# A change to a kernel

A Trainium2 kernel in raw Bass. Each change is traced through the code before it is run; then its result is given, and at the end why.

## The inputs

From the reference program:

~~~python
kernel_name = 'mk_seq_postln_d1_jaxref_r4_4f130a'
~~~

The reference program's inputs, by name, type and shape:

~~~text
L0_attn_x: float32 [4, 512, 1024]
L0_attn_wq: float32 [1024, 1024]
L0_attn_wk: float32 [1024, 256]
L0_attn_wv: float32 [1024, 256]
L0_attn_wo: float32 [1024, 1024]
L0_ffn_gate_t: int32 [3584, 1024]
L0_ffn_up_t: int32 [3584, 1024]
L0_ffn_down_t: int32 [1024, 3584]
L0_ffn_gate_s: float32 [3584]
L0_ffn_up_s: float32 [3584]
L0_ffn_down_s: float32 [1024]
~~~

## The kernel

This version passes the check below. Parts that the changes do not touch are left out, as marked.

~~~python
import collections
import itertools
from contextlib import ExitStack
import numpy as np
import concourse.bass as bass
from concourse import mybir
from concourse.alu_op_type import AluOpType as ALU
F32, F16, BF16, I32 = mybir.dt.float32, mybir.dt.float16, mybir.dt.bfloat16, mybir.dt.int32
ACT = mybir.ActivationFunctionType
P = 128
B, S, D = 4, 512, 1024
NH, NKV, HD = 32, 8, 32
REP = NH // NKV
FF = 3584
KD = D // P
NT = S // P
TILES = B * NT
HALF = 512
UH = 8
UNITS = NH // UH
NU = B * UNITS
UG = UH // REP
FC = FF // P
# ... lines 24 to 38 left out
ROW_HEADS = (4, 2, 1, 1)
ROW_USES = [(i, h) for i in range(NT) for h in range(0, UH, ROW_HEADS[i])]
OUT_SLOTS = (4, 5, 7, 8, 9, 11, 12, 13, 14, 14, 15, 15)
NROW = len(ROW_USES)
KEY_HEADS = (1, 1, 2, 4)
KEY_USES = [(G, j, h) for G in range(UG) for j in reversed(range(NT)) for h in range(0, REP, KEY_HEADS[j])]
NKEY = len(KEY_USES)
# ... lines 46 to 52 stand in the diff
NNAT = 2
FIRST = (("x", 0, 0), ("wq", 0, 0), ("wq", 0, 1), ("wkv", 0, 0), ("wkv", 0, 1), ("wkv", 0, 2), ("wkv", 0, 3), ("x", 0, 1), ("x", 0, 2), ("x", 0, 3), ("wq", 1, 0), ("wq", 1, 1))
NFIRST = len(FIRST)
PE, SC, VE, PO, SY = "PE", "ACT", "DVE", "POOL", "SP"
PASSES = 2
PT = TILES // PASSES
PAIRS = PT // 2
NF = FC // 2
ROUNDS = PASSES * NF
USES = 2 * ROUNDS
ND = 6
PLAIN = 2 * (ND - 1)
DOWN_ROUNDS = [list(range(p * NF + 2 * d, p * NF + (2 * d + 2 if d < ND - 1 else NF))) for p in range(PASSES) for d in range(ND)]
DOWN_OF = {r: q for q, rounds in enumerate(DOWN_ROUNDS) for r in rounds}
A_FORMS = {"A11": 0, "A12": 1, "S3": 2, "A22": 3, "S1": 4, "S2": 5, "S4": 6}
B_FORMS = {"B11": 0, "B21": 1, "T1": 2, "T2": 3, "B22": 4, "T3": 5, "T4": 6}
PRODUCTS = [("P", False, "A11", "B11"), ("Y", False, "A12", "B21"), ("Z", False, "S1", "T1"), ("P", True, "S2", "T2"),
            ("Z", True, "S4", "B22"), ("P", True, "S3", "T3"), ("P", True, "A22", "T4")]
NPR = len(PRODUCTS)
def bank_set(use):
    return use % 2 if use > 3 else 0
PRODUCT_ORDER = [(use, i) for use in range(USES) for i in range(NPR)]
for use in range(4, USES - 1):
    if use != 2 * NF - 1:
        at = PRODUCT_ORDER.index((use, NPR - 1))
        PRODUCT_ORDER[at:at + 2] = reversed(PRODUCT_ORDER[at:at + 2])
PRODUCT_N = {which: n + 1 for n, which in enumerate(PRODUCT_ORDER)}
BLOCKS = [(0, 0), (0, 1), (1, 1), (1, 0)]
DOWN_PRODUCTS = [(False, "A11", "B11", (0, 0)), (False, "S1", "T1", (1, 1)), (True, "S2", "T2", (0, 1)), (True, "S4", "B22", (0, 1)),
                 (True, "S3", "T3", (1, 1)), (False, "A12", "B21", (0, 0)), (True, "A22", "T4", (1, 0))]
DOWN_B = {"B11": 0, "T3": 1, "B21": 2, "B22": 3, "T1": 4, "T2": 5, "T4": 6}
DOWN_MADE = ["T1", "T3", "T2", "T4"]
# ... lines 85 to 99 stand in the diff
    return 2 * pair + odd, half
def down_before(q, m):
    earlier = [w for w in DOWNS[:DOWN_N[q, m]] if w[0] // ND == q // ND and down_block(*w) == down_block(q, m)]
    return earlier[-1] if earlier else None
DOWN_BEFORE = {which: down_before(*which) for which in DOWNS}
DOWN_LAST = {q: (q, m) for q, m in DOWNS}
def done_with(q, i):
# ... lines 107 to 113 stand in the diff
class Waits:
    def __init__(self, engine):
        self.engine, self.passed = engine, {}
    def wait_ge(self, sem, n):
        if n > self.passed.get(id(sem), 0):
            self.passed[id(sem)] = n
            self.engine.wait_ge(sem, n)
class Plan:
    def __init__(self):
        self.pieces, self.order, self.norms = {}, {e: [] for e in (PE, SC, VE, PO, SY)}, []
    def put(self, engine, rank, us, *name, after=(), takes=None, frees=None, lands=HOP, moves=0.0):
        assert name not in self.pieces, name
        self.pieces[name] = (engine, rank, us, after, takes, frees, lands, moves)
    def close(self):
        left, then = {}, collections.defaultdict(list)
# ... lines 129 to 133 left out
        may = {name: 0.0 for name in self.pieces}
# ... lines 135 to 141 left out
        for _ in self.pieces:
# ... lines 143 to 158 left out
            _, _, us, _, takes, frees, lands, moves = self.pieces[name]
# ... lines 160 to 177 left out
    def nth(self, engine, *kinds):
        chosen = [(k, w) for k, w in self.order[engine] if k in kinds]
        return {(k, *w): i + 1 for i, (k, w) in enumerate(chosen)}
def attention_plan(plan):
    put = plan.put
# ... lines 183 to 195 left out
    for n, (what, b, j) in enumerate(loads):
        at = ranks[what, b, j]
        before = n - 2 if n >= NFIRST + 2 else NFIRST - 1 if what == "wo" else -1
# ... lines 199 to 212 left out
        at = len(items) // 2
# ... lines 214 to 225 left out
    for n, (at, long, (what, w, t)) in enumerate(groups):
# ... lines 227 to 247 left out
        one = ("k" if what == "kv" else "q", w, t)
# ... lines 249 to 257 left out
        old = w - QS if one[0] == "q" else UNITS * (w - 1) - 1
        put(SY, end + 4, .4, "stack", *one, moves=TURN_MOVES, after=[("nat_lo", *one)] + (
            [("score_k", old, *KEY_USES[-1])] if old >= 0 else []))
    for u in range(NU):
        b, _ = units(u)
        at = SLOT * (u - 1) - 10.0
        for n, (i, h) in enumerate(ROW_USES):
            before = [("row_max", u, *ROW_USES[n - 2])] if n > 1 else [("row_max", u - 1, *ROW_USES[n - 2])] if u else []
            cols = ROW_HEADS[i] * (i + 2) * P
# ... lines 267 to 278 left out
    for m, (u, G, j, h) in enumerate(keys):
        b, _ = units(u)
        q = u * UG + G
        last, old = divmod(q - 1, UG), divmod(q - 2, UG)
        at = SLOT * (u + (m % NKEY) / NKEY)
        cols = KEY_HEADS[j] * (S - j * P)
        one = (u, G, j, h)
# ... lines 286 to 308 left out
    put = plan.put
# ... lines 310 to 319 left out
    for form in MADE[2:] if odd else MADE[:2]:
        n = MADE.index(form)
        at = end + 7 + 2 * n
        before = (pair, MADE[n - 1]) if n else (pair - 1, MADE[-1])
# ... lines 324 to 328 left out
                "T1": [("norm", tile), ("x1_lo", pair, "B21")], "T3": [("x1_form", pair, "T1"), ("x1_store", tile)],
# ... lines 330 to 336 left out
    put = plan.put
# ... lines 338 to 343 left out
def ffn_plan(plan):
    put = plan.put
    one = 8 * .216
    start = SLOT * NU + 6.0
    outputs = [("proj", "out", TILES - 1, 1, KD - 1)]
    over = outputs + [("xF_store", p, MADE[-1]) for p in range(TILES // 2)] + [("x1_store", t) for t in range(TILES)]
    scores = [("score_k", NU - 1, *KEY_USES[-1])]
    attention = [("pv", NU - 1, UG - 1, 0), ("sums", NU - 1, UG - 1)]
    clock, use_at, down_at = start, {}, {}
    left = list(DOWNS)
    for n in range(ROUNDS):
# ... lines 355 to 364 stand in the diff
    def ended(use, i):
        return ("product", use // 2, use % 2, i)
    for use in range(USES):
        n, w = divmod(use, 2)
        at = use_at[use]
# ... lines 370 to 376 stand in the diff
            if i == 0 and old is not None:
                after.append(("hidden" if old % 2 else "silu", old // 2, 3))
            elif i == 1 and old is not None:
                after.append(("copy", *divmod(old, 2), 0))
            elif i == 2 and old is not None:
                after.append(("sum", *divmod(old, 2), 1))
# ... lines 383 to 385 left out
        old = [[], [], []]
# ... lines 387 to 411 left out
        at = {form: use_at[use] + (2.8, 7.4, 8.4, 10)[k] * one + .8 for k, form in enumerate(HID_PLAIN)}
        at.update(S3=at["A21"] + 1.5, S1=at["A22"] + 1.5, S2=at["A22"] + 3, S4=at["A12"] + 1.5)
        forms, old = hid_forms(n), room_after(n)
        room = [("down", *DOWN_LAST[old])] if old is not None else []
        room += ([("acc", *DOWN_LAST[old])] if n >= NF else []) + (outputs if n > 1 else [])
        for f, form in enumerate(forms):
            k = HID_PLAIN.index(form) if form in HID_PLAIN else None
            before = [("hid_lo", n, forms[f - 1])] if f else []
            if form in HID_MADE:
                made = {"S3": [("hidden", n, 1)], "S1": [("hidden", n, 2), ("hid_form", n, "S3")], "S2": [("hid_form", n, "S1")],
                        "S4": [("hid_form", n, "S2"), ("hidden", n, 3), ("hid_lo", n, "S3")]}[form]
                put(PO, at[form] - 1.4, 1.35, "hid_form", n, form, after=made)
            put(SC, at[form], .65, "hid_hi", n, form, after=[("hidden", n, k) if k is not None else ("hid_form", n, form)] + room + (
                [("hid_hi", n, forms[f - 1])] if f else []))
            put(VE, at[form] + .7, .75, "hid_lo", n, form, after=[("hid_hi", n, form)] + before)
    for d, (q, m) in enumerate(DOWNS):
        at = down_at[q, m]
# ... lines 429 to 453 stand in the diff
            normed(plan, TILES + tile, [("acc", q, m)], at + one + 1)
# ... lines 455 to 486 stand in the diff
        put(SY, at, .4, "xF_load", p, form, pair, moves=TURN_MOVES, after=[
            ("xF_store", p * PAIRS + pair, form), ("proj", "q", NU - 1, NT - 1, KD - 1)] + (
            [ended(2 * NF - 1, i)] if p else []) + ([("xF_load", *FORM_LOADS[m - FLIGHT])] if m >= FLIGHT else []))
def block_kernel(nc, xT, x, wq, wkv, wo, gateT, upT, downT, gate_s, up_s, down_s,
# ... lines 491 to 496 stand in the diff
    plan.put(PO, SLOT, 3.0, "bound", 0, 0, after=[("bound", 0)])
    plan.put(VE, SLOT, .8, "bound", 1, after=[("bound", 0, 0)])
    attention_plan(plan)
# ... lines 500 to 502 left out
    with ctx:
        def sem(name):
            return ctx.enter_context(nc.semaphore(name))
        def sb(where, name, shape, dt):
            return where.enter_context(nc.sbuf_tensor(name, [P, *shape], dt))
        bank = [ctx.enter_context(nc.psum_tensor(f"bank{i}", [P, HALF], F32)) for i in range(8)]
# ... lines 509 to 550 left out
        BB = ctx.enter_context(ExitStack())
        xF = sb(BB, "x1_forms", [PAIRS, NPR, KD * P], F16)
        gate_t = sb(BB, "gate_blocks", [4, HALF], F32)
        w_form = sb(BB, "weight_forms", [4, NPR, HALF], F16)
        w_page = [sb(BB, f"w_page{i}", [D], F32) for i in range(3)]
        up_t = sb(BB, "up_blocks", [3, HALF], F32)
        ring = [sb(BB, f"down_forms{i}", [3 * NPR * HALF], F16) for i in range(3)]
        hid_f = [r[:, 0:2 * NPR * HALF].rearrange("p (f a c) -> p f a c", f=NPR, a=2) for r in ring]
# ... lines 559 to 567 stand in the diff
        s_const, s_scale, s_set = sem("const_dma"), sem("scale_dma"), sem("const_set")
        s_first = [sem(f"first_page_dma{i}") for i in range(NFIRST)]
        s_page = [sem(f"page_dma{i}") for i in range(2)]
        s_hi, s_lo = sem("split_hi"), sem("split_lo")
        s_proj, s_proj_taken, s_v = sem("projected"), sem("projection_taken"), sem("v_copied")
        s_rot, s_add, s_nhi, s_nlo = sem("rotated"), sem("rope_added"), sem("nat_hi"), sem("nat_lo")
        s_stack = [sem(f"stack_dma{i}") for i in range(NNAT)]
        s_sq, s_max, s_part, s_mtr, s_mcopy = (
            sem("score_q"), sem("row_max"), sem("max_part"), sem("max_tr"), sem("max_copied"))
        s_mrow = [sem(f"max_row_dma{n}") for n in range(MROWS)]
        s_sk, s_exp, s_caus, s_pv = sem("score_k"), sem("exp"), sem("causal"), sem("pv")
        s_pre, s_sums = sem("presum"), sem("sums")
        s_scale_att, s_ahi, s_alo = sem("att_scaled"), sem("att_hi"), sem("att_lo")
        s_att = [sem(f"att_store_dma{i}") for i in range(2)]
        s_att_in = sem("att_load_dma")
        s_row = [sem(f"row_load_dma{i}") for i in range(2)]
        s_res, s_stat, s_newton, s_norm = sem("residual"), sem("norm_stat"), sem("newton"), sem("normed")
        s_x1 = [sem(f"x1_store_dma{i}") for i in range(2)]
        s_x1hi, s_x1lo = sem("x1_hi"), sem("x1_lo")
        s_x1f, s_xF = sem("x1_form"), sem("x1_form_store_dma")
        s_xF_in = [[sem(f"x1_form{i}_load_dma{pair}") for pair in range(PAIRS)] for i in range(NPR)]
        s_wpage = [sem(f"w_page_dma{i}") for i in range(3)]
# ... lines 590 to 595 stand in the diff
        s_last, s_half, s_out = sem("last_added"), sem("half_stats"), sem("out_dma")
        proj = [w for k, w in plan.order[PE] if k == "proj" and w[3] == KD - 1]
        proj_n = {w[:3]: n for n, w in enumerate(proj)}
        taken = plan.nth(VE, "rotate", "residual")
        row_n = {w: n for n, (k, w) in enumerate([p for p in plan.order[PE] if p[0] == "score_q"])}
        rot_n = {w: n for n, (k, w) in enumerate([p for p in plan.order[VE] if p[0] == "rotate"])}
        for engine, kind in ((PO, "rope_add"), (SC, "nat_hi"), (VE, "nat_lo"), (SY, "stack")):
# ... lines 603 to 605 left out
        for engine, kind in ((SC, "split_hi"), (VE, "split_lo")):
# ... lines 607 to 610 left out
        cast_n = plan.nth(SC, "w_cast")
# ... lines 612 to 615 left out
        for engine, kind in ((VE, "x1_lo"), (SY, "xF_store")):
# ... lines 617 to 623 left out
        def x1_form_of(pair, form):
            even, odd = row_of(2 * pair), row_of(2 * pair + 1)
            left, right = slice(0, HALF), slice(HALF, D)
# ... lines 627 to 644 left out
        def source_of(what, b, j):
            if what == "wkv":
                return wkv[j]
            if what == "wo":
                return wo[:, j:j + 1, :]
            return (xT if what == "x" else wq)[b, j]
# ... lines 651 to 663 stand in the diff
            old = room_after(n)
            if old is not None:
                on.wait_ge(s_down, DOWN_N[DOWN_LAST[old]] + 1)
            on.wait_ge(s_last, 2 * PT * (n // NF))
# ... lines 668 to 706 left out
        def tensor_program(e):
# ... lines 708 to 717 left out
            for kind, which in plan.order[PE]:
                if kind == "proj":
                    what, w, part, k = which
# ... lines 721 to 727 left out
                    if what == "out":
# ... lines 729 to 731 left out
                        dst, cols = bank[n % 2][:, :], slice(part * HALF, (part + 1) * HALF)
                        left, right = att, wo_p
                        rows = slice(0, P)
                    elif what == "q":
# ... lines 736 to 738 left out
                        dst, cols = bank[n % 2][:, 0:UH * HD], slice(g * UH * HD, (g + 1) * UH * HD)
                        left, right = xT_p, wq_p
                    else:
                        on.wait_ge(s_lo, split_n["x", w, part] + 1)
                        on.wait_ge(s_lo, split_n["wkv", 0, k // 2] + 1)
                        dst, cols = bank[n % 2][:, :], slice(0, 2 * NKV * HD)
                        left, right = xT_p, wkv_p
# ... lines 746 to 751 left out
                elif kind == "score_q":
                    u, i, h0 = which
                    b, m, n = u // UNITS, row_n[which], (i + 1) * P
                    to = bank[3 + m % 2][:, 0:ROW_HEADS[i] * n].rearrange("p (h c) -> p h c", c=n)
# ... lines 756 to 773 left out
                elif kind == "score_k":
                    u, G, j, h0 = which
                    b, lo, m, n = u // UNITS, j * P, key_n(*which), S - j * P
                    to = bank[5 + m % 2][:, 0:KEY_HEADS[j] * n].rearrange("p (h c) -> p h c", c=n)
# ... lines 778 to 808 left out
                            t = nc.tensor.matmul(bank[TRANS][h * HD:(h + 1) * HD, j * P:S], ones[:, :], p32[j][:, h, :],
                                                 start=j == 0, stop=j == 1, tile_position=(0, h * HD))
                    t.then_inc(s_sums, 1)
                elif kind == "product":
# ... lines 813 to 821 stand in the diff
                    on.wait_ge(s_max, NU * NROW)
                    old = use_before(use)
                    if use == 5:
                        on.wait_ge(s_proj_taken, len(taken))
                        on.wait_ge(s_mcopy, NU)
                        on.wait_ge(s_scale_att, 4 * NU * UG)
                    elif i == 0 and use:
                        on.wait_ge(s_hid if old % 2 else s_silu, 4 * (old // 2 + 1))
                    elif i == 1 and use:
                        on.wait_ge(s_copy, 3 * old + 1)
                    elif i == 2 and use:
                        on.wait_ge(s_blk, 3 * old + 2)
# ... lines 834 to 841 left out
                    for k, a in itertools.product(range(KD // 2), range(2)):
                        col = (a * (KD // 2) + k) * P
                        t = nc.tensor.matmul(strassen[bank_set(use)][to][:, :], w_form[:, use % 4, A_FORMS[a_form], k * P:(k + 1) * P],
                                             xF[:, :, B_FORMS[b_form], col:col + P], start=not added and k == a == 0,
                                             stop=k == KD // 2 - 1 and a == 1, skip_group_check=True)
                    t.then_inc(s_prod, 1)
                elif kind == "down":
                    q, m = which
                    n, rounds = DOWN_N[which], DOWN_ROUNDS[q]
# ... lines 851 to 866 stand in the diff
                        added, a_form, b_form, _ = DOWN_PRODUCTS[i]
                        for r in rounds:
                            on.wait_ge(s_hlo, lo_n(r, a_form))
# ... lines 870 to 876 stand in the diff
                                                     stop=r == rounds[-1] and a == 1, skip_group_check=True)
                    t.then_inc(s_down, 1)
        def scalar_program(e):
            on = Waits(e)
# ... lines 881 to 886 left out
            for kind, which in plan.order[SC]:
# ... lines 888 to 938 left out
                elif kind == "norm":
                    n = ln_n[which[0]]
                    slot, tile = n % 2, which[0] % TILES
                    to = row_of(tile)[:, :] if which[0] < TILES else acc[:, tile % PT, :]
                    on.wait_ge(s_newton, 14 * (n + 1))
                    nc.scalar.activation(to, to, ACT.Identity, bias=rstd[:, slot, 2:3], scale=rstd[:, slot, 1:2]).then_inc(s_norm, 1)
                elif kind == "w_cast":
                    n, (w, r, c) = w_n[which], which
                    on.wait_ge(s_wpage[n % 3], 16 * (n // 3 + 1))
                    if w < 2:
                        use = 2 * r + w
# ... lines 950 to 960 stand in the diff
                    use = 2 * n + w
                    to = (up_t if w else gate_t)[:, (0, 2, 1)[i], :]
                    on.wait_ge(s_prod, PRODUCT_N[use, (1, 2, 3)[i]])
                    attention_over(on)
                    if n and plain(n - 1):
# ... lines 966 to 975 left out
                    nc.scalar.activation(to, strassen[bank_set(use)][("Y", "Z", "P")[i]][:, :], ACT.Copy).then_inc(s_copy, 1)
                elif kind == "silu":
# ... lines 978 to 982 left out
                    else:
                        on.wait_ge(s_prod, PRODUCT_N[2 * n, NPR - 1])
                        on.wait_ge(s_hlo, HID_BASE[n])
                    src = gate_t[:, k, :] if k < 3 else strassen[bank_set(2 * n)]["P"][:, :]
                    nc.scalar.activation(gate_t[:, k, :], src, ACT.Silu,
                                         scale=sg[:, 2 * (n % NF) + r:2 * (n % NF) + r + 1]).then_inc(s_silu, 1)
                elif kind == "hid_hi":
                    n, form = which
                    to, made = hid_of(n, form)
# ... lines 992 to 999 left out
        def vector_program(e):
# ... lines 1001 to 1005 left out
            for kind, which in plan.order[VE]:
# ... lines 1007 to 1014 left out
                elif kind == "rotate":
                    what, w, t = which
# ... lines 1017 to 1088 left out
                elif kind == "residual":
                    tile, h = which
                    n = proj_n["out", tile, h]
                    cols = slice(h * HALF, (h + 1) * HALF)
# ... lines 1093 to 1099 left out
                elif kind == "norm_stats":
# ... lines 1101 to 1106 left out
                    nc.vector.tensor_scalar(v, mv[:, slot, 1:2], EPS, None, ALU.add).then_inc(s_stat, 1)
                    on.wait_ge(s_stat, 3 * n + 2)
                    nc.vector.tensor_scalar(r.bitcast(I32), v.bitcast(I32), -0.5, float(0x5F3759DF),
                                            ALU.mult, ALU.add).then_inc(s_stat, 1)
                elif kind == "x1_lo":
                    before_form(on, *which)
                    on.wait_ge(s_x1hi, made_n[which] + 1)
                    nc.vector.scalar_tensor_tensor(x1_p[:, 1, :], x1_form_of(*which), X1_UP, x1_p[:, 0, :],
                                                   ALU.mult, ALU.subtract).then_inc(s_x1lo, 1)
# ... lines 1116 to 1131 left out
                elif kind == "w_form":
                    use, k = which
                    form = [w_form[:, use % 4, i, :] for i in range(NPR)]
                    for c in range(2):
                        on.wait_ge(s_cast, cast_n["w_cast", use % 2, use // 2, c])
                    on.wait_ge(s_wform, 4 * use + k)
# ... lines 1138 to 1143 stand in the diff
                    block = (up_t if w else gate_t)[:, k, :]
                    on.wait_ge(s_copy, 3 * use + (1, 3, 3)[k])
                    on.wait_ge(s_prod, PRODUCT_N[use, (0, 4, 5)[k]])
                    nc.vector.tensor_tensor(block, strassen[bank_set(use)]["Z" if k == 1 else "P"][:, :], block, ALU.add).then_inc(s_blk, 1)
                elif kind == "hidden":
# ... lines 1149 to 1153 left out
                    else:
                        on.wait_ge(s_prod, PRODUCT_N[2 * n + 1, NPR - 1])
# ... lines 1156 to 1158 left out
                elif kind == "hid_lo":
                    n, form = which
                    to, made = hid_of(n, form)
                    on.wait_ge(s_hhi, lo_n(n, form))
                    nc.vector.tensor_tensor(to[:, 1, :], made, to[:, 0, :], ALU.subtract).then_inc(s_hlo, 1)
# ... lines 1164 to 1166 left out
                elif kind == "acc":
                    q, m = which
                    n, (p, part), (i, h) = DOWN_N[which], divmod(q, ND), down_block(q, m)
                    cols, old = slice(h * HALF, (h + 1) * HALF), DOWN_BEFORE[which]
                    got, dst = down_bank[n % 2], acc[:, i, cols]
                    on.wait_ge(s_down, n + 1)
# ... lines 1173 to 1196 left out
        def gpsimd_program(e):
# ... lines 1198 to 1201 left out
            for kind, which in plan.order[PO]:
                if kind == "rope_add":
                    r = rot_n[which]
                    what, w, t = which
                    on.wait_ge(s_proj_taken, taken["rotate", what, w, t])
                    to = ropeA[:, r % NNAT, :]
# ... lines 1208 to 1215 left out
                elif kind == "presum":
# ... lines 1217 to 1220 left out
                    to = p32[j][:, :, P:S - j * P]
# ... lines 1222 to 1243 left out
                elif kind == "scale_row":
# ... lines 1245 to 1247 left out
                    on.wait_ge(s_acc, DOWN_N[done_with(p * ND + ND - 2, i)] + 1)
                    nc.gpsimd.tensor_tensor(acc[:, i, :], acc[:, i, :], ds, ALU.mult).then_inc(s_scaled, 1)
                elif kind == "hid_form":
                    n, form = which
                    _, to = hid_of(n, form)
                    k = hform_n["hid_form", n, form]
                    on.wait_ge(s_hid, 4 * n + {"S3": 2, "S1": 3, "S2": 3, "S4": 4}[form])
                    if form == "S3":
                        nc.gpsimd.tensor_tensor(to, gate_t[:, 0, :], gate_t[:, 1, :], ALU.subtract).then_inc(s_hform, 1)
                    elif form == "S1":
                        nc.gpsimd.tensor_tensor(to, gate_t[:, 1, :], gate_t[:, 2, :], ALU.add).then_inc(s_hform, 1)
                    elif form == "S2":
                        on.wait_ge(s_hform, k - 1)
                        nc.gpsimd.tensor_tensor(to, up_t[:, 1, :], gate_t[:, 0, :], ALU.subtract).then_inc(s_hform, 1)
                    else:
# ... lines 1263 to 1277 stand in the diff
                    left, right = slice(0, HALF), slice(HALF, D)
                    to = x1_form_of(pair, form)
                    on.wait_ge(s_norm, norm_n["norm", 2 * pair + 1])
                    on.wait_ge(s_x1f, form_n["x1_form", pair, form] - 1)
                    if form == "T1":
                        on.wait_ge(s_x1lo, made_n[pair, "B22"])
                        nc.gpsimd.tensor_tensor(to, odd[:, left], even[:, left], ALU.subtract).then_inc(s_x1f, 1)
                    elif form == "T3":
                        on.wait_ge(s_x1[1], 16 * (pair + 1))
                        nc.gpsimd.tensor_tensor(to, odd[:, right], odd[:, left], ALU.subtract).then_inc(s_x1f, 1)
                    elif form == "T2":
                        on.wait_ge(s_x1lo, made_n[pair, "T1"] + 1)
                        nc.gpsimd.tensor_tensor(to, odd[:, left], even[:, left], ALU.add).then_inc(s_x1f, 1)
                    else:
                        on.wait_ge(s_x1lo, made_n[pair, "T3"] + 1)
                        nc.gpsimd.tensor_tensor(to, even[:, right], t1[:, :], ALU.subtract).then_inc(s_x1f, 1)
        def sync_program(e):
            on = Waits(e)
            for kind, which in plan.order[SY]:
# ... lines 1297 to 1303 left out
                elif kind == "stack":
                    what, w, t = which
# ... lines 1306 to 1336 left out
                elif kind == "row_load":
# ... lines 1338 to 1341 left out
                    else:
                        on.wait_ge(s_x1[tile % 2], 16 * (tile // 2))
                        on.wait_ge(s_x1f, 4 * (tile // 2))
                        if tile % 2:
                            on.wait_ge(s_x1lo, NPR * (tile // 2))
# ... lines 1347 to 1355 left out
                elif kind == "xF_load":
                    p, form, pair = which
                    i = B_FORMS[form]
                    on.wait_ge(s_xF, 16 * (made_n[p * PAIRS + pair, form] + 1))
                    on.wait_ge(s_proj, PROJ_LAST_Q)
                    if p:
                        on.wait_ge(s_prod, PRODUCT_N[2 * NF - 1, i])
# ... lines 1363 to 1366 left out
                    e.dma_start_transpose(xF[:, pair, i, :].rearrange("p (c t) -> p c t", c=KD),
                                          xF_dram[p * PAIRS + pair, i]).then_inc(s_xF_in[i][pair], 16)
                elif kind == "w_load":
                    n, (w, r, c) = w_n[which], which
                    on.wait_ge(s_cast, n - 2)
# ... lines 1372 to 1387 stand in the diff
                    on.wait_ge(s_norm, norm_n["norm", TILES + tile])
                    e.dma_start(out[tile], acc[:, tile % PT, :]).then_inc(s_out, 16)
            on.wait_ge(s_out, 16 * TILES)
        with nc.Block() as block:
# ... lines 1392 to 1444 left out
~~~

## The check

Each version is built for the chip and then run in the instruction-level simulator with its race detector on. The run must end, and the outputs must be finite and agree with the reference within bounds. A version can fail by a data race, a semaphore race, a deadlock, NaN or inf, wrong values, a read of memory that it has not written, or a refusal by the build. The simulator fills memory that was never written with NaN and refuses most reads of bytes that still belong to an earlier tile.

## Change 1, to the kernel above

~~~diff
--- before.py
+++ after.py
@@ -46,7 +46,7 @@
 SLOT = 46.0
 HOP = .15
 LANDS = 1.9
-PAGE_MOVES, FORM_MOVES, TURN_MOVES = 1.85, .95, 1.31
+PAGE_MOVES, FORM_MOVES, TURN_MOVES, FORMS_MOVE = 1.85, .95, 1.31, 3.3
 HELD = 1e9
 PROJ_US = {"q": 2.62, "kv": 5.2, "out": 5.2}
 QS = 3
@@ -85,15 +85,15 @@
 HID_FORMS = ["A11", "S3", "A22", "S1", "S2", "A12", "S4"]
 HID_MADE = ["S3", "S1", "S2", "S4"]
 HID_PLAIN = ["A11", "A21", "A22", "A12"]
-DOWNS = [(q, m) for q in range(PASSES * ND) for m in range(PAIRS * NPR if q % ND < ND - 1 else 2 * PT)]
+DOWNS = [(q, m) for q in range(PASSES * ND) for m in range(PAIRS * NPR if ND <= q < PASSES * ND - 1 else 2 * PT)]
 DOWN_N = {which: n for n, which in enumerate(DOWNS)}
 def plain(n):
-    return n % NF >= PLAIN
+    return n < NF or n % NF >= PLAIN
 def hid_forms(n):
     return HID_PLAIN if plain(n) else HID_FORMS
 HID_BASE = [sum(len(hid_forms(r)) for r in range(n)) for n in range(ROUNDS + 1)]
 def down_block(q, m):
-    if q % ND == ND - 1:
+    if plain(DOWN_ROUNDS[q][0]):
         return divmod(m, 2)
     pair, i = divmod(m, NPR)
     odd, half = DOWN_PRODUCTS[i][3]
@@ -107,7 +107,9 @@
     return [w for w in DOWNS if w[0] == q and down_block(*w)[0] == i][-1]
 def room_after(n):
     p, r = divmod(n, NF)
-    return DOWN_OF[p * NF + min(r - 3, PLAIN - 1)] if r > 2 else p * ND - 1 if p else None
+    if p == 0:
+        return DOWN_OF[r - 4] if r > 3 else None
+    return DOWN_OF[p * NF + min(r - 3, PLAIN - 1)] if r > 2 else p * ND - 1
 MADE = ["B11", "B21", "B22", "T1", "T3", "T2", "T4"]
 FORM_LOADS = [(p, product[3], pair) for p in range(PASSES) for product in PRODUCTS for pair in range(PAIRS)]
 FLIGHT = 3
@@ -355,10 +357,10 @@
         for w in range(2):
             use_at[2 * n + w] = clock
             clock += NPR * one
-            for _ in range(10):
+            for _ in range(4 if n < NF else 10):
                 if left and DOWN_ROUNDS[left[0][0]][-1] < n:
                     down_at[left.pop(0)] = clock
-                    clock += one / 2
+                    clock += one if n < NF else one / 2
         while n % NF == NF - 1 and left and DOWN_ROUNDS[left[0][0]][-1] <= n:
             down_at[left.pop(0)] = clock
             clock += 2 * one
@@ -370,7 +372,10 @@
         for i, (_, _, _, form) in enumerate(PRODUCTS):
             at = use_at[use] + (i + (0, 0, 1, 2, 2, 2, 3)[i]) * one
             after = [("xF_load", n // NF, form, pair) for pair in range(PAIRS)]
-            after += [("w_cast", w, n, 0)] if i < 2 else [("w_form", use, (0, 0, 0, 1, 2, 3, 3)[i])]
+            if n < NF:
+                after += [("w_cast", w, n, 0)] if i < 2 else [("w_form", use, (0, 0, 0, 1, 2, 3, 3)[i])]
+            else:
+                after += [("w_in", use)]
             n_back = PRODUCT_N[use, i] - 2
             after += [ended(*PRODUCT_ORDER[n_back])] if n_back >= 0 else [("exp", NU - 1, *KEY_USES[-1]), ("row_max", NU - 1, *ROW_USES[-1])]
             old = use_before(use)
@@ -429,25 +434,26 @@
         p, part = divmod(q, ND)
         i, h = down_block(q, m)
         tile, rounds = p * PT + i, DOWN_ROUNDS[q]
-        if part < ND - 1:
+        if not plain(rounds[0]):
             _, a_form, b_form, _ = DOWN_PRODUCTS[m % NPR]
             after = [("hid_lo", r, a_form) for r in rounds]
-            after += [("d_form", r, b_form) if b_form in DOWN_MADE else ("w_cast", 2, r, int(b_form[1]) - 1) for r in rounds]
+            after += [("d_form", r, b_form) if b_form in DOWN_MADE else ("d_in", r) for r in rounds]
         else:
-            after = [("hid_lo", rounds[-1], HID_PLAIN[-1])] + [("w_cast", 2, r, c) for r in rounds for c in range(2)]
-        put(PE, at + 5, one * len(rounds) / (4 if part < ND - 1 else 2), "down", q, m, after=after + (
+            after = [("hid_lo", rounds[-1], HID_PLAIN[-1])]
+            after += [("w_cast", 2, r, c) for r in rounds for c in range(2)] if p == 0 else [("d_in", r) for r in rounds]
+        put(PE, at + 5, one * len(rounds) / (2 if plain(rounds[0]) else 4), "down", q, m, after=after + (
             [("down", *DOWNS[d - 1])] if d else [("att_scale", NU - 1, UG - 1)]) + ([("acc", *DOWNS[d - 2])] if d > 1 else []))
         room = [("acc", *DOWNS[d - 1])] if d else []
         if DOWN_BEFORE[q, m] is None:
             room += outputs if i == 0 else over
             room += [("out_store", tile - PT)] if p else []
         if part < ND - 1:
-            put(VE, at + one / 2, .72, "acc", q, m, after=[("down", q, m)] + room)
+            put(VE, at + one / (1 if plain(rounds[0]) else 2), .72, "acc", q, m, after=[("down", q, m)] + room)
         else:
             put(VE, at + one, 2.2, "acc", q, m, after=[("down", q, m), ("ds_scale", p), ("add_x1", tile)] + room + stats_free(plan, len(plan.norms)))
         if part == ND - 2 and (q, m) == done_with(q, i):
             put(PO, at + one + 1, 2.4, "scale_row", tile, after=[("acc", q, m), ("ds_scale", p)])
-            put(SY, at + one, .4, "last_x1", tile, moves=PAGE_MOVES, after=over + [("down", *DOWN_LAST[q - 1])] + (
+            put(SY, at + one, .4, "last_x1", tile, moves=PAGE_MOVES, after=over + ([("down", *DOWN_LAST[q - 1])] if p else []) + (
                 [("add_x1", tile - 1)] if tile else []))
             put(VE, at + one + 5, 1.25, "add_x1", tile, after=[("scale_row", tile), ("last_x1", tile)])
         if h and part == ND - 1:
@@ -455,32 +461,39 @@
             put(SY, at + one + 8, .4, "out_store", tile, moves=PAGE_MOVES, after=[("norm", TILES + tile)])
     for p in range(PASSES):
         at = down_at[p * ND + ND - 2, 0]
-        put(SY, at, .4, "ds_load", p, moves=PAGE_MOVES, after=over + [("down", *DOWN_LAST[p * ND + ND - 3])])
+        put(SY, at, .4, "ds_load", p, moves=PAGE_MOVES, after=over + ([("down", *DOWN_LAST[p * ND + ND - 3]), ("acc", *DOWN_LAST[p * ND - 1])] if p else []))
         put(VE, at + 4, 1.3, "ds_scale", p, after=[("ds_load", p), ("bound", 1)])
     pages = [(w, 0, c) for w in range(2) for c in range(2)]
-    for n in range(ROUNDS):
+    for n in range(NF):
         for w in range(2):
-            pages += [(w, n + 1, c) for c in range(2) if n + 1 < ROUNDS]
-            if w == int(n % 2 == 1 or n % NF == 0):
-                pages += [(2, n, c) for c in range(2)]
+            pages += [(w, n + 1, c) for c in range(2) if n + 1 < NF] + [(2, n, w)]
     for i, (w, r, c) in enumerate(pages):
         use = 2 * r + w
-        at = (use_at[use] - 12 if w < 2 else use_at[2 * r + 1] - 6 + c) if r else start
+        at = (use_at[use] - 12 if w < 2 else use_at[2 * r + 1] - 12 + c) if r else start
         put(SY, at - 6, .4, "w_load", w, r, c, moves=PAGE_MOVES, after=scores + ([("w_cast", *pages[i - 3])] if i > 2 else []))
-        room = [ended(use - 4, NPR - 1)] if w < 2 and use > 3 else []
+        room = []
+        if w < 2 and use > 3:
+            room = [ended(use - 4, NPR - 1), ("w_store", use - 4)]
         if w == 2:
-            old = room_after(r)
-            room = outputs + ([("down", *DOWN_LAST[old])] if old is not None else []) + (
-                [("acc", *DOWN_LAST[old])] if old is not None and r >= NF else [])
+            room = outputs + ([("down", *DOWN_LAST[DOWN_OF[r - 4]]), ("d_store", r - 4)] if r > 3 else [])
         put(SC, at, 1.06, "w_cast", w, r, c, after=[("w_load", w, r, c)] + room + ([("w_cast", *pages[i - 1])] if i else []))
         if w < 2 and c == 1:
             for k in range(4):
                 put(VE, at + 1 + .5 * k, .45, "w_form", use, k,
                     after=[("w_cast", w, r, 0), ("w_cast", w, r, 1)] + ([("w_form", use, k - 1)] if k else [("w_form", use - 1, 3)] if use else []))
-        if w == 2 and c == 1 and not plain(r):
+            put(SY, at + 6, .4, "w_store", use, moves=FORMS_MOVE, after=[("w_form", use, 3)])
+        if w == 2 and c == 1:
+            put(SY, at + 6, .4, "d_store", r, moves=PAGE_MOVES, after=[("w_cast", w, r, 0), ("w_cast", w, r, 1)])
+    for n in range(NF, ROUNDS):
+        for use in range(2 * n, 2 * n + 2):
+            put(SY, use_at[use] - 20, .4, "w_in", use, moves=FORMS_MOVE, after=[ended(use - 4, NPR - 1), ("w_store", use - 2 * NF)] + (
+                [("w_store", use - 4)] if use - 4 < 2 * NF else []))
+        at, old = use_at[2 * n + 1] - 6, room_after(n)
+        put(SY, at, .4, "d_in", n, moves=PAGE_MOVES, after=[("d_store", n - NF), ("down", *DOWN_LAST[old])] + (
+            [("acc", *DOWN_LAST[old])] if old == ND - 1 else []))
+        if not plain(n):
             for k, form in enumerate(DOWN_MADE):
-                put(PO, at + 1 + 1.35 * k, 1.35, "d_form", r, form, after=[("w_cast", w, r, 0), ("w_cast", w, r, 1)] + (
-                    [("d_form", r, DOWN_MADE[k - 1])] if k else []))
+                put(VE, at + 6 + .5 * k, .45, "d_form", n, form, after=[("d_in", n)] + ([("d_form", n, DOWN_MADE[k - 1])] if k else []))
     for m, (p, form, pair) in enumerate(FORM_LOADS):
         i = [product[3] for product in PRODUCTS].index(form)
         at = SLOT * (NU - 1) + 1.4 * m if p == 0 else use_at[2 * NF - 1] + (i + 1) * one
@@ -491,6 +504,8 @@
                  rope, causal, identH, identB, out):
     x1_dram = nc.dram_tensor("x1_spill", [TILES, P, D], F32, kind="Internal").ap()
     att_dram = nc.dram_tensor("att_spill", [B, NT, P, 2, KD, P], F16, kind="Internal").ap()
+    wF_dram = nc.dram_tensor("weight_forms_spill", [2 * NF, P, NPR * HALF], F16, kind="Internal").ap()
+    wd_dram = nc.dram_tensor("w_down_spill", [NF, P, 2 * D], F16, kind="Internal").ap()
     xF_dram = nc.dram_tensor("x1_forms_spill", [TILES // 2, NPR, P, 2 * HALF], F16, kind="Internal").ap()
     plan = Plan()
     plan.put(VE, SLOT, .4, "bound", 0, after=[("proj", "q", 1, NT - 1, KD - 1)])
@@ -559,9 +574,9 @@
         wd_f = [r[:, 2 * NPR * HALF:3 * NPR * HALF].rearrange("p (f c) -> p f c", f=NPR) for r in ring]
         hid_end, wd_end = 8 * HALF, 12 * HALF
         hid_p = [ring[i][:, at:at + hid_end].rearrange("p (f a c) -> p f a c", f=4, a=2)
-                 for i, at in ((1, 0), (2, 0), (0, 0), (0, wd_end))]
+                 for i, at in ((0, 0), (1, 0), (2, 0), (0, wd_end))]
         wd_p = [ring[i][:, at:at + 2 * D].rearrange("p (c d) -> p c d", c=2)
-                for i, at in ((1, hid_end), (2, hid_end), (0, hid_end), (2, wd_end + 2 * D))]
+                for i, at in ((0, hid_end), (1, hid_end), (2, hid_end), (2, wd_end + 2 * D))]
         ds, x1_row = (ring[1][:, wd_end + 2 * D * i:wd_end + 2 * D * (i + 1)].bitcast(F32) for i in range(2))
         last = ring[2][:, wd_end:wd_end + 2 * D].bitcast(F32)
         acc = sb(BB, "acc", [PT, D], F32)
@@ -590,6 +605,8 @@
         s_cast, s_wform = sem("w_cast"), sem("w_form")
         s_prod, s_copy, s_blk, s_silu, s_hid = sem("product"), sem("copied"), sem("block_sum"), sem("silu"), sem("hidden")
         s_hform, s_dform = sem("hid_form"), sem("down_form")
+        s_wst, s_win = ([sem(f"weight_forms_{what}_dma{i}") for i in range(4)] for what in ("store", "load"))
+        s_dst, s_din = [sem(f"w_down_store_dma{i}") for i in range(4)], [sem(f"w_down_load_dma{i}") for i in range(2)]
         s_hhi, s_hlo, s_down, s_acc = sem("hid_hi"), sem("hid_lo"), sem("down"), sem("acc")
         s_bound, s_ds, s_ds_in, s_xrow, s_scaled, s_added = (
             sem("bound"), sem("ds_scaled"), sem("ds_dma"), sem("x1_row_dma"), sem("row_scaled"), sem("x1_added"))
@@ -651,13 +668,17 @@
         def as_parts(what, page):
             return page.rearrange("p (k c) -> p k c", k={"x": KD, "wkv": 2, "wq": 4, "wo": 1}[what])
         hform_n = plan.nth(PO, "hid_form")
-        dform_n = plan.nth(PO, "d_form")
+        dform_n = plan.nth(VE, "d_form")
         def lo_n(n, form):
             return HID_BASE[n] + hid_forms(n).index(form) + 1
+        def place_of(n):
+            return n % 4 if n < NF else (1, 2, 0, 3)[n % NF - PLAIN]
+        def din_n(n):
+            return (n - NF) // 2 + 1
         def hid_of(n, form):
             if plain(n):
                 k = HID_PLAIN.index(form)
-                return hid_p[n % NF - PLAIN][:, k], gate_t[:, k, :]
+                return hid_p[place_of(n)][:, k], gate_t[:, k, :]
             made = {"S3": up_t[:, 0, :], "S1": up_t[:, 1, :], "S2": up_t[:, 2, :], "S4": up_t[:, 0, :]}
             return hid_f[n % NF % 3][:, HID_FORMS.index(form)], made[form] if form in made else gate_t[:, HID_PLAIN.index(form), :]
         def place_free(on, n):
@@ -813,9 +834,12 @@
                     n, w, i = which
                     use = 2 * n + w
                     to, added, a_form, b_form = PRODUCTS[i]
-                    if i < 2:
+                    if n >= NF:
+                        on.wait_ge(s_win[use % 4], 16 * ((use - 2 * NF) // 4 + 1))
+                    elif i < 2:
                         on.wait_ge(s_cast, cast_n["w_cast", w, n, 0])
-                    on.wait_ge(s_wform, 4 * use + (0, 0, 1, 2, 3, 4, 4)[i])
+                    else:
+                        on.wait_ge(s_wform, 4 * use + (0, 0, 1, 2, 3, 4, 4)[i])
                     for pair in range(PAIRS):
                         on.wait_ge(s_xF_in[B_FORMS[b_form]][pair], 16 * (n // NF + 1))
                     on.wait_ge(s_exp, NU * NKEY)
@@ -851,16 +875,19 @@
                     to = down_bank[n % 2]
                     on.wait_ge(s_acc, n - 1)
                     on.wait_ge(s_scale_att, 4 * NU * UG)
-                    if q % ND == ND - 1:
+                    if plain(rounds[0]):
                         i, h = divmod(m, 2)
                         cols = slice(h * HALF, (h + 1) * HALF)
                         on.wait_ge(s_hlo, HID_BASE[rounds[-1] + 1])
                         for r, c in itertools.product(rounds, range(2)):
-                            on.wait_ge(s_cast, cast_n["w_cast", 2, r, c])
+                            if r < NF:
+                                on.wait_ge(s_cast, cast_n["w_cast", 2, r, c])
+                            else:
+                                on.wait_ge(s_din[r % 2], 16 * din_n(r))
                             k = BLOCKS.index((c, i % 2))
                             for a in range(2):
-                                t = nc.tensor.matmul(to[:, :], hid_p[r % NF - PLAIN][:, k, a, i // 2 * P:(i // 2 + 1) * P],
-                                                     wd_p[r % NF - PLAIN][:, c, cols], start=r == rounds[0] and c == a == 0,
+                                t = nc.tensor.matmul(to[:, :], hid_p[place_of(r)][:, k, a, i // 2 * P:(i // 2 + 1) * P],
+                                                     wd_p[place_of(r)][:, c, cols], start=r == rounds[0] and c == a == 0,
                                                      stop=r == rounds[-1] and c == a == 1)
                     else:
                         pair, i = divmod(m, NPR)
@@ -870,7 +897,7 @@
                             if b_form in DOWN_MADE:
                                 on.wait_ge(s_dform, dform_n["d_form", r, b_form])
                             else:
-                                on.wait_ge(s_cast, cast_n["w_cast", 2, r, int(b_form[1]) - 1])
+                                on.wait_ge(s_din[r % 2], 16 * din_n(r))
                             for a in range(2):
                                 t = nc.tensor.matmul(to[:, :], hid_f[r % NF % 3][:, HID_FORMS.index(a_form), a, pair * P:(pair + 1) * P],
                                                      wd_f[r % NF % 3][:, DOWN_B[b_form], :], start=not added and r == rounds[0] and a == 0,
@@ -950,11 +977,13 @@
                         scores_over(on)
                         if use > 3:
                             on.wait_ge(s_prod, PRODUCT_N[use - 4, NPR - 1])
+                            on.wait_ge(s_wst[use % 4], 16 * (use // 4))
                         to = w_form[:, use % 4, 2 * c:2 * c + 2, :].rearrange("p a b -> p (a b)")
                     else:
                         projections_over(on)
                         place_free(on, r)
-                        to = wd_p[r % NF - PLAIN][:, c, :] if plain(r) else wd_f[r % NF % 3][:, 2 * c:2 * c + 2, :].rearrange("p a b -> p (a b)")
+                        on.wait_ge(s_dst[r % 4], 16 * (r // 4))
+                        to = wd_p[place_of(r)][:, c, :]
                     nc.scalar.activation(to, w_page[n % 3][:, :].bitcast(I32), ACT.Copy).then_inc(s_cast, 1)
                 elif kind == "copy":
                     n, w, i = which
@@ -1138,6 +1167,14 @@
                     to, left, right, op = ((4, 2, 3, ALU.add), (5, 4, 0, ALU.subtract), (6, 1, 5, ALU.subtract),
                                            (2, 0, 2, ALU.subtract))[k]
                     nc.vector.tensor_tensor(form[to], form[left], form[right], op).then_inc(s_wform, 1)
+                elif kind == "d_form":
+                    n, form = which
+                    b = wd_f[n % NF % 3]
+                    on.wait_ge(s_din[n % 2], 16 * din_n(n))
+                    on.wait_ge(s_dform, dform_n["d_form", n, form] - 1)
+                    to, left, right, op = {"T1": (4, 1, 0, ALU.subtract), "T3": (1, 3, 1, ALU.subtract),
+                                           "T2": (5, 1, 0, ALU.add), "T4": (6, 2, 5, ALU.subtract)}[form]
+                    nc.vector.tensor_tensor(b[:, to, :], b[:, left, :], b[:, right, :], op).then_inc(s_dform, 1)
                 elif kind == "sum":
                     n, w, k = which
                     use = 2 * n + w
@@ -1263,15 +1300,6 @@
                         on.wait_ge(s_hform, k - 1)
                         on.wait_ge(s_hlo, lo_n(n, "S3"))
                         nc.gpsimd.tensor_tensor(to, gate_t[:, 3, :], up_t[:, 2, :], ALU.subtract).then_inc(s_hform, 1)
-                elif kind == "d_form":
-                    n, form = which
-                    b = wd_f[n % NF % 3]
-                    for c in range(2):
-                        on.wait_ge(s_cast, cast_n["w_cast", 2, n, c])
-                    on.wait_ge(s_dform, dform_n["d_form", n, form] - 1)
-                    to, left, right, op = {"T1": (4, 1, 0, ALU.subtract), "T3": (1, 3, 1, ALU.subtract),
-                                           "T2": (5, 1, 0, ALU.add), "T4": (6, 2, 5, ALU.subtract)}[form]
-                    nc.gpsimd.tensor_tensor(b[:, to, :], b[:, left, :], b[:, right, :], op).then_inc(s_dform, 1)
                 elif kind == "x1_form":
                     pair, form = which
                     even, odd = row_of(2 * pair), row_of(2 * pair + 1)
@@ -1372,16 +1400,41 @@
                     scores_over(on)
                     ch = 2 * r % FC + c
                     e.dma_start(w_page[n % 3][:, :].bitcast(I32), (gateT, upT, downT)[w][ch]).then_inc(s_wpage[n % 3], 16)
+                elif kind == "w_store":
+                    use = which[0]
+                    on.wait_ge(s_wform, 4 * use + 4)
+                    e.dma_start(wF_dram[use], w_form[:, use % 4, :, :].rearrange("p f c -> p (f c)")).then_inc(s_wst[use % 4], 16)
+                elif kind == "d_store":
+                    n = which[0]
+                    for c in range(2):
+                        on.wait_ge(s_cast, cast_n["w_cast", 2, n, c])
+                    e.dma_start(wd_dram[n], wd_p[place_of(n)].rearrange("p c d -> p (c d)")).then_inc(s_dst[n % 4], 16)
+                elif kind == "w_in":
+                    use = which[0]
+                    on.wait_ge(s_prod, PRODUCT_N[use - 4, NPR - 1])
+                    for i in range(4):
+                        on.wait_ge(s_wst[i], 16 * len(range(i, min(2 * NF, use - 2 * NF + 1), 4)))
+                    on.wait_ge(s_wst[use % 4], 16 * len(range(use % 4, 2 * NF, 4)))
+                    e.dma_start(w_form[:, use % 4, :, :].rearrange("p f c -> p (f c)"), wF_dram[use - 2 * NF]).then_inc(s_win[use % 4], 16)
+                elif kind == "d_in":
+                    n = which[0]
+                    place_free(on, n)
+                    for i in range(4):
+                        on.wait_ge(s_dst[i], 16 * len(range(i, NF, 4)))
+                    to = wd_p[place_of(n)].rearrange("p c d -> p (c d)") if plain(n) else wd_f[n % NF % 3][:, 0:4, :].rearrange("p f c -> p (f c)")
+                    e.dma_start(to, wd_dram[n - NF]).then_inc(s_din[n % 2], 16)
                 elif kind == "ds_load":
                     outputs_over(on)
-                    on.wait_ge(s_down, DOWN_N[DOWN_LAST[which[0] * ND + ND - 3]] + 1)
+                    if which[0]:
+                        on.wait_ge(s_down, DOWN_N[DOWN_LAST[which[0] * ND + ND - 3]] + 1)
                     e.dma_start(ds, down_s.partition_broadcast(P)).then_inc(s_ds_in, 16)
                 elif kind == "last_x1":
                     tile = which[0]
                     on.wait_ge(s_x1[tile % 2], 16 * (tile // 2 + 1))
                     on.wait_ge(s_added, tile)
                     outputs_over(on)
-                    on.wait_ge(s_down, DOWN_N[DOWN_LAST[tile // PT * ND + ND - 3]] + 1)
+                    if tile >= PT:
+                        on.wait_ge(s_down, DOWN_N[DOWN_LAST[tile // PT * ND + ND - 3]] + 1)
                     e.dma_start(x1_row, x1_dram[tile]).then_inc(s_xrow, 16)
                 elif kind == "out_store":
                     tile = which[0]
~~~

### Trace

1. Hunks in order.
- Constants: `FORMS_MOVE` added.
- `DOWNS`, `plain`, `down_block`: pass 0 becomes wholly plain; pass 1 keeps the seven-product form for q = 6..10.
- `room_after`: new rule for pass 0.
- `ffn_plan`: pacing; product dependencies become `w_in` in pass 1; down dependencies become `d_in`; `last_x1` and `ds_load` lose a dependency in pass 0; weight pages only for pass 0; new pieces `w_store`, `d_store`, `w_in`, `d_in`; `d_form` moves to VE.
- New DRAM tensors `wF_dram`, `wd_dram`.
- `hid_p`, `wd_p` permuted; `place_of`, `din_n` added.
- Semaphores `s_wst[4]`, `s_win[4]`, `s_dst[4]`, `s_din[2]`.
- PE waits, the cast waits, the vector `d_form`, and the sync DMAs.

2. Constants. FC = 28, NF = 14, ROUNDS = 28, PLAIN = 10, PT = 8. Down groups q = 0..4 hold rounds (0,1)..(8,9), q = 5 holds 10..13; q = 6..10 hold 14..23 in twos, q = 11 holds 24..27. Pass 0 has 16 downs for every q. `DOWN_N` for q = 6 starts at 96, and `DOWNS` and `down_block` agree on which q are plain.

3. Do the four places overlap? Each ring has 10752 fp16 elements. Places 0, 1, 2 take [0, 6144) of rings 0, 1, 2; place 3 takes ring 0 [6144, 10240) and ring 2 [8192, 10240). `ds` and `x1_row` take ring 1 [6144, 10240), `last` takes ring 2 [6144, 8192). They are disjoint, so removing the down wait from `ds_load` and `last_x1` in pass 0 uncovers nothing. In pass 1, `(1, 2, 0, 3)[n % NF - PLAIN]` restores the old mapping.

4. Place reuse in pass 0. Round 4 reuses place 0 and waits for `DOWN_OF[0]` = 0; round 13 reuses place 1 and waits for `DOWN_OF[9]` = 4. The cast also waits `s_dst[r % 4]` at `16 * (r // 4)`, that is, the store of r-4. Closed.

5. Product waits. For i < 2 the wait on `s_wform` is gone in pass 0. Those products read `w_form` slots 0 and 1; the vector forms write 4, 5, 6, 2. The cast of c = 0 supplies both slots. Nothing is lost.

6. Weight form round trip. Cast of use 4 waits `s_wst[0]` ≥ 16, so stores sharing a semaphore never overlap. `w_in` of use 28 waits the products of use 24 and `s_wst[0]` ≥ 112, all seven stores of that slot. The store covers slots 0..6, all written before `4 * use + 4`. `s_win[0]`: use 32 loads only after the last product of use 28, which itself waited for 16. This semaphore is serialised.

7. Layout of the down weights. `wd_p` stores c then d, 2 x 1024; `d_in` puts that in `wd_f` slots 0..3, two slots per c, as the old cast did. The vector `d_form` uses slots 1-0, 3-1, 1+0, 2-5 in a chain held by `s_dform`. SBUF fp16 operands are legal on VectorE.

8. Does a pass 1 hidden write run over a `d_store` still reading? `hid_f` covers [0, 7168), which includes place 0's weights at [4096, 6144). The scalar writer has only `place_free`, which names no `s_dst`. The overlapping forms of round 14 are S2 and A12, both after `hidden` of round 14. If, as the ranks suggest, `d_form` 14 (rank `use_at[29]`) is earlier on VE than the last `hidden` of round 14, it passed `s_din[0]` ≥ 16, and `d_in` 14 had waited for every `s_dst`. For A12 an order through VE then exists; it rests on the plan's ranking.

9. Now `s_din`, two semaphores for loads of alternating rounds. The load is `place_free(on, n)`, the `s_dst` waits, then `.then_inc(s_din[n % 2], 16)`; the reader waits `16 * din_n(r)` with `din_n` = (n - 14)//2 + 1. Is load n known to have landed before load n+2 starts? There is no wait on `s_din` in the sync program, so the order must come through `place_free` or another of SP's waits.
- n = 15 and 17: load 17 waits for q = 6, whose matmuls waited for load 15. Ordered.
- n = 16 and 18: load 18 waits q = 6; round 16 belongs to q = 7. The rank of `d_form` 16 (`use_at[33]`) lies before the late `acc` pieces of q = 6, and PE waits for those through `s_acc`, so VE carries the order. The pair 14 and 16 needs a similar chain through VE sums, the scalar `silu` and product (30, 0); plausible.

10. The last trips have no `d_form`, because rounds 24..27 are plain. For n = 25, r = 11, `room_after` gives `DOWN_OF[14 + 8]` = 10. For n = 27, r = 13, it gives `DOWN_OF[14 + 9]` = 10. Both loads wait for the very same value of `s_down`, and `s_last` at 16. Both increment `s_din[1]`. Load 25 takes it from 80 to 96, load 27 from 96 to 112.

11. Does anything else order them? The only reader of either load is q = 11, `on.wait_ge(s_din[r % 2], 16 * din_n(r))`, and q = 11 starts after `hid_lo` of round 27. Sync instructions between them may be `w_in`, which wait on `s_prod` and `s_wst`; products do not read `wd_p`, and the hidden forms do not depend on `d_in`. No engine waits for 96 on `s_din[1]` before load 27 is issued. Sharing the sync queue gives no completion order: the Trainium skill, on DMA, says later transfers can finish pieces earlier on other engines.

12. Consequence. At r = 25 the PE waits for 96 and then reads place 2. That 96 may be reached by a mixture, say 10 increments of load 25 and 6 of load 27. The skill's DMA page describes exactly this case and asks for one semaphore per in-flight slot. The wait for 112 comes only at r = 27, after the matmuls of r = 25 in the loop.

13. The pair 24 and 26 is similar: load 24 waits q = 9, load 26 waits q = 10, and q = 10 reads neither. At r = 24 the wait on `s_din[0]` for 96 can be met in part by load 26.

14. Remaining places. Pass 1 `ds_load` waits q = 9, which covers ring 1's users r = 1, 4, 7. In pass 0 `scale_row` uses `done_with` on plain blocks, m = 2i + 1. The body of `acc` is partly left out; the printed body of `place_free` shows no `s_din`.

15. Weighing. The values come out right if loads land in issue order, so wrong numbers are unlikely in one run. The ordering gap on `s_din[1]` between rounds 25 and 27, and on `s_din[0]` between 24 and 26, exists on every schedule, and a detector that follows waits and increments should report it. The place hazard of step 8 is weaker. The forecast is a semaphore race at the down matmuls of q = 11.

Verdict before the run: it fails with a semaphore race (chance of passing: 27 in 100).

### Result

The version failed with a semaphore race.

~~~text
SemaphoreRace: DVE (I-18196) waits for semaphore $211 w_down_load_dma0 >= 16, which can be met by SP (I-22559) (incremented it to 16) and also by SP (I-22561) (incremented it to 32): on hardware the wait may pass after either.
~~~

## Trying a fix

DVE, at what is likely the first "d_form" of round 14, waits for s_din[0] at 16 * din_n(14) = 16. SP's load 14 makes that 16; its load 16, din_n = 2, adds up to 32 on the same semaphore. Steps 9 to 13 name the missing order, but step 9 takes 14 and 16 as ordered. They are not: room_after(14) and room_after(16) both return 5, so both place_free calls accept the same s_down and s_last values, and the s_dst counts are final for both. The new "d_in" branch with `s_din[n % 2]` set this off. Load n must follow the landing of load n - 2. One SP wait for 16 * (din_n(n) - 1) supplies that for every pair, 24/26 and 25/27 included; the plan gets the matching edge. s_win, s_wst and s_dst already have such orders.

~~~diff
--- before.py
+++ after.py
@@ -491,4 +491,5 @@
         at, old = use_at[2 * n + 1] - 6, room_after(n)
         put(SY, at, .4, "d_in", n, moves=PAGE_MOVES, after=[("d_store", n - NF), ("down", *DOWN_LAST[old])] + (
+            [("d_in", n - 2)] if n > NF + 1 else []) + (
             [("acc", *DOWN_LAST[old])] if old == ND - 1 else []))
         if not plain(n):
@@ -1422,4 +1423,5 @@
                     for i in range(4):
                         on.wait_ge(s_dst[i], 16 * len(range(i, NF, 4)))
+                    on.wait_ge(s_din[n % 2], 16 * (din_n(n) - 1))
                     to = wd_p[place_of(n)].rearrange("p c d -> p (c d)") if plain(n) else wd_f[n % NF % 3][:, 0:4, :].rearrange("p f c -> p (f c)")
                     e.dma_start(to, wd_dram[n - NF]).then_inc(s_din[n % 2], 16)
~~~

Each load's increments now follow all 16 increments of the load before it on that semaphore, so no reader's count can be met by a later load. For rounds 14 and 15 the new count is 0 and is skipped. The plan edge keeps SP from reaching a wait before its own earlier load, so no deadlock is expected. The remaining risks are a slightly shifted plan order and a second race hidden so far, such as the stores of step 8, whose order rests on VE ranks. Chance of passing: 80 in 100.

The patched version passed the check.

The run confirms that the race is gone; it was the simulator's run, not one on a chip. The patch cures the fault: one wait on SP puts each load behind the full landing of load n - 2. It gives up the overlap of those two transfers, and whatever follows on SP's queue waits as well. The wait was not tested without the added plan edge, so the need for the edge is not proven. The hazard of step 8 was left as it was.

## Why change 1 failed

The rule that decides is the one on the Trainium skill's DMA page: two DMAs in flight must not share a semaphore on which a wait takes only the earlier one's count, because a later DMA's engines can fill the earlier one's count. An increment that a wait did not count is safe once it is ordered after that wait, or after the increments that the wait counted.

Before the change the down weights came through `w_page`. "w_load" waited for `s_cast` at `n - 2`, and "d_form" waited for ACT's casts, not for a DMA.

By that page a chip could be harmed: VectorE could read part of load 14 stale (not run).

The trace in hindsight. The mechanism is right, but the reported pair is another one. Steps 10 to 12 decided it, with `s_din` shared by loads 25 and 27; the message names `w_down_load_dma0`.

Step 9 is false on the reported pair: "The pair 14 and 16 needs a similar chain through VE sums", called "plausible". It was a guess, made without comparing what the two loads wait for. The lines that may end `place_free` are left out; that nothing there orders load 16 rests on the message.

Step 15 misplaces the report: "a semaphore race at the down matmuls of q = 11"; the waiter is DVE.

The gaps at 25/27 and 24/26 recount correctly (groups 10 and 10; 9 and 10). The message does not report them, and the same wait in the patched version closes them. Step 8 and the 16/18 chain in step 9 rest on plan order that is left out; the message does not settle them.

To carry over. When DMA loads alternate over a few semaphores, compute for each pair sharing one what the later load waits for, including the first pairs, where two rounds may get the same room condition. Where a reader waits for the earlier load's count alone, the later load must be ordered after the earlier load's full count, or after a reader that waited for it.
